# A change to a kernel

A Trainium2 kernel in raw Bass. Each change is traced through the code before it is run; then its result is given, and at the end why.

## The inputs

From the reference program:

~~~python
kernel_name = 'mk_metaformer_d1_conv_nchw256_0f2dba'
_drawn_inputs = setup_inputs
def setup_inputs(seed: int = 0):
    np.random.seed(seed)
    _w = jnp.asarray
    def _rec_inputs():
        import jax
        import jax.numpy as jnp
        _gk = jax.random.key(seed)
        x = -0.0009896 + 1 * jax.random.normal(jax.random.fold_in(_gk, 1), (2, 256, 56, 56), jnp.float32)
        return x
    x = _rec_inputs()
    def _L0_conv_setup():
        import jax, jax.numpy as jnp
        import numpy as np
        K = 7
        NH = 8
        def _window_start(L, k):
            i = jnp.arange(L)
            return jnp.clip(i - k // 2, 0, L - k)
        key = jax.random.key(seed)
        ks = jax.random.split(key, 5)
        B, C, H, W = (2, 256, 56, 56)
        return {'x': jax.random.normal(ks[0], (B, C, H, W), dtype=jnp.float32), 'w_qkv': jax.random.normal(ks[1], (3 * C, C), dtype=jnp.float32) * 0.02, 'b_qkv': jnp.zeros((3 * C,), dtype=jnp.float32), 'rpb': jax.random.normal(ks[2], (NH, 2 * K - 1, 2 * K - 1), dtype=jnp.float32) * 0.02, 'w_proj': jax.random.normal(ks[3], (C, C), dtype=jnp.float32) * 0.02, 'b_proj': jnp.zeros((C,), dtype=jnp.float32)}
    _L0_conv_all = _L0_conv_setup()
    _L0_conv_in = {k: v for k, v in _L0_conv_all.items() if k in ('w_qkv', 'b_qkv', 'rpb', 'w_proj', 'b_proj', )}
    del _L0_conv_all
    def _L0_ffn_setup():
        import jax, jax.numpy as jnp
        import numpy as np
        TOP_K = 2
        key = jax.random.key(seed)
        ks = jax.random.split(key, 4)
        B, L, D, H, E = (8, 4096, 256, 1024, 8)
        s = 0.02
        return {'x': jax.random.normal(ks[0], (B, L, D), jnp.float32), 'Wg': jax.random.normal(ks[1], (D, E), jnp.float32) * s, 'bg': jnp.zeros((E,), jnp.float32), 'W1': jax.random.normal(ks[2], (E, D, H), jnp.float32) * s, 'b1': jnp.zeros((E, H), jnp.float32), 'W2': jax.random.normal(ks[3], (E, H, D), jnp.float32) * s, 'b2': jnp.zeros((E, D), jnp.float32)}
    _L0_ffn_all = _L0_ffn_setup()
    _L0_ffn_in = {k: v for k, v in _L0_ffn_all.items() if k in ('Wg', 'bg', 'W1', 'b1', 'W2', 'b2', )}
    del _L0_ffn_all
    return {
        "x": x,
        "L0_conv_w_qkv": _L0_conv_in["w_qkv"],
        "L0_conv_b_qkv": _L0_conv_in["b_qkv"],
        "L0_conv_rpb": _L0_conv_in["rpb"],
        "L0_conv_w_proj": _L0_conv_in["w_proj"],
        "L0_conv_b_proj": _L0_conv_in["b_proj"],
        "L0_ffn_Wg": _L0_ffn_in["Wg"],
        "L0_ffn_bg": _L0_ffn_in["bg"],
        "L0_ffn_W1": _L0_ffn_in["W1"],
        "L0_ffn_b1": _L0_ffn_in["b1"],
        "L0_ffn_W2": _L0_ffn_in["W2"],
        "L0_ffn_b2": _L0_ffn_in["b2"],
    }
def setup_inputs(seed=0):
    import zlib
    import numpy as np
    out = dict(_drawn_inputs(seed))
    spreads = {'L0_conv_b_qkv': (0.0, 0.1),
     'L0_conv_b_proj': (0.0, 0.1),
     'L0_ffn_bg': (0.0, 0.1),
     'L0_ffn_b1': (0.0, 0.307),
     'L0_ffn_b2': (0.0, 0.1)}
    factors = {'L0_conv_w_qkv': 3.096, 'L0_conv_rpb': 28.237}
    for name, (base, spread) in spreads.items():
        noise = np.random.default_rng([zlib.crc32(name.encode()), seed]).standard_normal(out[name].shape)
        drawn = base * np.exp(spread * noise) if base else spread * noise
        out[name] = jnp.asarray(drawn.astype(out[name].dtype))
    for name, factor in factors.items():
        out[name] = (out[name] * factor).astype(out[name].dtype)
    return out
~~~

## The kernel

This version passes the check below. Parts that the changes do not touch are left out, as marked.

~~~python
import math
import concourse.bass as bass
from concourse import mybir
from contextlib import ExitStack
F32 = mybir.dt.float32
F16 = mybir.dt.float16
BF16 = mybir.dt.bfloat16
I32 = mybir.dt.int32
U32 = mybir.dt.uint32
ALU = mybir.AluOpType
ACT = mybir.ActivationFunctionType
AX = mybir.AxisListType
B, C, H, W = 2, 256, 56, 56
# ... lines 14 to 19 left out
QT = 112
# ... lines 21 to 24 left out
KEYS = KR * KCOL
BANDS = H // QR
COLS = W // QC
BAND = QR * W
GROUPS = TOKENS // BAND
TPG = BAND // QT
# ... lines 31 to 38 left out
E, FH = 8, 1024
HC = FH // 128
ST = 256
CHOICES = 2 * TOKENS
HT = ST // 2
NT = ((CHOICES + E * (HT - 1)) // HT + 1) // 2
PAIRS = E // 2
PAIR0 = NT - PAIRS - 3
# ... lines 47 to 49 left out
TAIL = C
ROW = TAIL + 1 + 2 * E
# ... lines 52 to 55 left out
WSCALE = 64.0
# ... lines 57 to 63 left out
def attention_tiles(nc, c):
    def sb(name, shape, dt):
        return c.enter_context(nc.sbuf_tensor("h_" + name, shape, dt))
    def sem(name):
        return c.enter_context(nc.semaphore("h_" + name))
# ... lines 69 to 84 left out
def k_part(src, s, r0, h):
    return src[:, 2 + h, bass.ds(s * H * W + r0 * W, KR * W)].rearrange("(h d) n -> d h n", d=HD)
def q_part(src, s, r, h):
    return src[:, h, bass.ds(s * H * W + r * BAND, BAND)].rearrange("(h d) n -> d h n", d=HD)
# ... lines 89 to 104 left out
def load_values(queue, ht, v_rows, s, t, r0):
    grid = v_rows.rearrange("(b h w) c -> b h w c", b=B, h=H)
    for j in range(2):
        queue.dma_start(ht["v"][:, t, j, :], grid[s, bass.ds(r0 + j * KC_ROWS, KC_ROWS), key_col(t):key_col(t) + KCOL, :]
                        ).then_inc(ht["v_in"][t], 16)
def stage_a(nc, x, wqkv, bqk, brow, rpb, w1, ident, rpb_pad, rpb_cols, qk_hi, qk_lo, v_rows, bias, w1s, ht, q_mask, k_mask,
            ident16, bproj, op):
    with ExitStack() as c:
        def sb(name, shape, dt):
            return c.enter_context(nc.sbuf_tensor(name, shape, dt))
        def sem(name):
            return c.enter_context(nc.semaphore(name))
# ... lines 117 to 126 left out
        xg = sb("a_x", [QT, 2, TPG, C], F32)
# ... lines 128 to 139 left out
        ps_q = c.enter_context(nc.psum_tensor("a_ps_q", [128, 4, 512], F32))
# ... lines 141 to 178 left out
        def w1_part(n, e, s):
            return w1s[:, bass.ds(e, 1), n, s * WCH:(s + 1) * WCH].rearrange("p a n -> p (a n)")
        with nc.Block() as block:
            @block.sync
            def _(sp):
                def load(s, tok):
                    sp.dma_start(xg[:, s], x[bass.ds(tok, BAND), :].rearrange("(t p) c -> p t c", p=QT)
                                 ).then_inc(x_in[s], 16)
                def load_w1(s, e):
                    sp.dma_start(w1_in[:, s], w1[:, bass.ds(e, 1), s * WCH:(s + 1) * WCH
                                                 ].rearrange("p a n -> p (a n)")).then_inc(w1_ld[s], 16)
                def step(s, tok, e, more):
# ... lines 191 to 197 left out
                    sp.dma_start(qk_hi[:, :, bass.ds(tok, BAND)], o_hi[:, s]).then_inc(stored_hi[s], 16)
                    sp.dma_start(qk_lo[:, :, bass.ds(tok, BAND)], o_lo[:, s]).then_inc(stored_lo[s], 16)
                    sp.wait_ge(v_out, s + 1)
                    sp.dma_start(v_rows[bass.ds(tok, BAND), :].rearrange("(t p) c -> p t c", p=QT),
# ... lines 202 to 233 left out
            def _(dve):
# ... lines 235 to 239 left out
                def normalise(s):
                    dve.wait_ge(x_in[s], 16)
                    dve.sem_inc(x_in[s], -16)
                    for t in range(TPG):
                        last = dve.bn_stats(st6[:, s, t, :], xg[:, s, t, :])
# ... lines 245 to 249 left out
                def scale(s):
# ... lines 251 to 255 left out
                    for t in range(TPG):
                        last = dve.tensor_scalar(xn[:, s, t, :], xg[:, s, t, :], st2[:, s, t, 0:1], rs[:, s, t:t + 1],
                                                 ALU.subtract, ALU.mult)
# ... lines 259 to 263 left out
                def step(s, ahead, last):
# ... lines 265 to 268 left out
                    for m in range(4):
# ... lines 270 to 272 left out
                        else:
                            low = dve.scalar_tensor_tensor(kept(o_lo, s, m), chunk(ps_q, m), b_qk[:, m:m + 1],
                                                           kept(o_hi, s, m), ALU.add, ALU.subtract)
# ... lines 276 to 294 left out
                def bias_rows():
                    link(dve.tensor_scalar(b_f[:, 0:C], b_f[:, 0:C], HD ** -0.5, None, ALU.mult), 1)
# ... lines 297 to 309 left out
                dve.tensor_scalar(w_f[:, :, 0:C], w_f[:, :, 0:C], HD ** -0.5, None, ALU.mult).then_inc(scaled, 1)
# ... lines 311 to 344 left out
            def _(act):
# ... lines 346 to 356 left out
                def w1_high(s, e):
                    act.wait_ge(w1_ld[s], 16)
                    act.sem_inc(w1_ld[s], -16)
                    act.activation(w1_part(0, e, s), w1_in[:, s], ACT.Copy, scale=WSCALE)
                def w1_scaled(s):
                    act.activation(w1_in[:, s], w1_in[:, s], ACT.Copy, scale=WSCALE).then_inc(w1_hi, 1)
# ... lines 363 to 448 left out
            def _(pe):
# ... lines 450 to 459 left out
                def step(s, last):
                    pe.wait_ge(xt_ok, 1)
                    pe.sem_inc(xt_ok, -1)
                    for m in range(4):
                        if m < 2:
                            pe.matmul(ps_q[:, m, 0:BAND], b_rows[:, m * 128:(m + 1) * 128], even[:, :], start=True, stop=False)
                        for n in range(3 * KC):
                            (w, xx), k = parts[n % 3], n // 3
                            mm = pe.matmul(ps_q[:, m, 0:BAND], w[:, k, m * 128:(m + 1) * 128], xx[:, s, k, :],
                                           start=n == 0 and m >= 2, stop=n == 3 * KC - 1)
                        mm.then_inc(q_ok, 1)
# ... lines 471 to 474 left out
                    for t in range(TPG):
                        out = ps_v[0:QT, t // 2, (t % 2) * C:(t % 2 + 1) * C]
                        pe.matmul(out, even[:, 0:QT], b_rows[:, C:2 * C], start=True, stop=False)
                        for n in range(3 * KC):
                            (w, xx), k = parts[n % 3], n // 3
                            mm = pe.matmul(out, xx[:, s, k, t * QT:(t + 1) * QT], w[:, k, 2 * C:3 * C],
                                           start=False, stop=n == 3 * KC - 1)
                        if t % 2:
                            mm.then_inc(v_ok, 1)
# ... lines 484 to 491 left out
def projection_rows(nc, c):
    def sb(name, shape, dt):
        return c.enter_context(nc.sbuf_tensor("p_" + name, shape, dt))
    return {
# ... lines 496 to 502 left out
        "b_ld": c.enter_context(nc.semaphore("p_b_ld")), "b_step": c.enter_context(nc.semaphore("p_b_step")),
    }
def opening(nc, c):
    def sb(name, shape, dt):
        return c.enter_context(nc.sbuf_tensor("o_" + name, shape, dt, side="right"))
    def sem(name):
        return c.enter_context(nc.semaphore("o_" + name))
# ... lines 510 to 526 left out
def stage_b(nc, qk_hi, qk_lo, v_rows, bias, q_mask, k_mask, ident16, attn, x, wproj, wg, bg, ident, consts, tri,
            tok_no, tile_consts, op, ht):
    with ExitStack() as c:
        def sb(name, shape, dt):
            return c.enter_context(nc.sbuf_tensor(name, shape, dt))
        def sem(name):
            return c.enter_context(nc.semaphore(name))
# ... lines 534 to 545 left out
        ps_s = c.enter_context(nc.psum_tensor("b_ps_s", [128, 4, 512], F32))
# ... lines 547 to 576 left out
        def store_half(queue, r, n, h):
            s, t = n // COLS, n % COLS
            queue.dma_start(tiles[s, bass.ds(r * COLS + t, 1), :, h * 128:(h + 1) * 128].rearrange("a q c -> (a q) c"),
# ... lines 580 to 582 left out
        with nc.Block() as block:
# ... lines 584 to 637 left out
            def _(pe):
# ... lines 639 to 642 left out
                def scores(j, opens):
# ... lines 644 to 649 left out
                    for u in range(2):
                        hp = 2 * (j % SPT) + u
                        for rows, q, k in ((128, q_st1, k_st1), (96, q_st2, k_st2)):
                            mm = pe.matmul(ps_s[:, j % 4, u * KEYS:(u + 1) * KEYS],
# ... lines 654 to 657 left out
                    mm.then_inc(s_ok, 1)
# ... lines 659 to 712 left out
            def _(dve):
                dve.wait_ge(clear, 1)
                def bias_and_max(j, u, off):
# ... lines 716 to 718 left out
                    dve.tensor_tensor_reduce(
                        out=s_sb[:, j % RING, u * KEYS:(u + 1) * KEYS].rearrange("p (r w) -> p r w", w=KCOL),
                        in0=ps_s[:, j % 4, u * KEYS:(u + 1) * KEYS].rearrange("p (r w) -> p r w", w=KCOL),
                        in1=bias[:, hp, y:y + KR, xx:xx + KCOL], scale=-1.0, scalar=3.0e38, op0=ALU.add, op1=ALU.min,
# ... lines 723 to 725 left out
                def pair(off, first, last):
# ... lines 727 to 739 left out
                    def normalise(n):
# ... lines 741 to 743 left out
                        for h in range(2):
                            lanes = slice(h * TQ, (h + 1) * TQ)
                            done = dve.tensor_tensor(
                                o_sb[lanes, n % COLS], heads(n)[lanes, :, h * HD:(h + 1) * HD],
                                inv[lanes, n % 2, :].rearrange("p (a b) -> p a b", b=1).to_broadcast([TQ, HP, HD]),
                                ALU.mult)
# ... lines 750 to 840 left out
def stage_c(nc, x, attn, w2, b1, b2, ident16, x1_out, slots_dram, spare, carry, w2s, keep, op):
    with ExitStack() as c:
        def sb(name, shape, dt):
            return c.enter_context(nc.sbuf_tensor(name, shape, dt))
        def sem(name):
            return c.enter_context(nc.semaphore(name))
# ... lines 847 to 869 left out
        past = sb("c_past", [1, NT, E], F32)
        move = sb("c_move", [1, NT, E], F32)
        start = sb("c_start", [1, NT], F32)
        pad_no = sb("c_pad_no", [1, E], I32)
        expert_f = sb("c_expert_f", [1, NT], F32)
# ... lines 875 to 884 left out
        tile_no = tc[0:1, E + 1:E + 1 + NT]
        full_at = tc[0:1, E + 1 + NT:E + 1 + NT + MAXT]
# ... lines 887 to 925 left out
        with nc.Block() as block:
            @block.sync
            def _(sp):
# ... lines 929 to 963 left out
                for e in range(E // 2):
                    row = sp.value_load(pad_no[0:1, e:e + 1], min_val=0, max_val=ROWS - ST)
                    sp.dma_start(slots_dram[bass.ds(row, ST), :], spare).then_inc(pad_in, 16)
# ... lines 967 to 1037 left out
            def _(act):
# ... lines 1039 to 1064 left out
                def high_w2(p):
                    act.wait_ge(w2_ld[p % 2], 16 * (p // 2 + 1))
                    act.activation(w2_part(0, p), w_in[:, p % 2], ACT.Copy, scale=WSCALE).then_inc(w2_hi, 1)
# ... lines 1068 to 1080 left out
                for e in range(E // 2, E):
                    row = act.value_load(pad_no[0:1, e:e + 1], min_val=0, max_val=ROWS - ST)
                    act.dma_start(slots_dram[bass.ds(row, ST), :], spare).then_inc(pad_in, 16)
            @block.gpsimd
            def _(pool):
                def send(i):
# ... lines 1087 to 1089 left out
                    for b in range(2 * groups(i)):
                        pool.indirect_dma_start(out=slots_dram, out_offset=bass.IndirectOffsetOnAxis(
                            ap=slot[:, s, b:b + 1], axis=0), in_=xs[:, s, b // 2, :], in_offset=None).then_inc(sent[s], 16)
# ... lines 1093 to 1097 left out
            def _(dve):
# ... lines 1099 to 1103 left out
                def residual(i):
# ... lines 1105 to 1110 left out
                    if n == GPS:
                        dve.tensor_tensor(x1[:, s].rearrange("p (b g) c -> p b (g c)", b=2), ps_p[:, :, :],
                                          x_sb[:, s].rearrange("p (b g) c -> p b (g c)", b=2), ALU.add).then_inc(add_ok, 1)
                    else:
                        dve.tensor_tensor(x1[:, s, 0:n, :].rearrange("p g c -> p (g c)"), ps_p[:, 0, 0:n * C],
                                          x_sb[:, s, 0:n, :].rearrange("p g c -> p (g c)"), ALU.add).then_inc(add_ok, 1)
# ... lines 1117 to 1123 left out
                def scales(i):
# ... lines 1125 to 1127 left out
                    dve.scalar_tensor_tensor(shift[:, s, 0:n], st2[:, s, 0:n, 0], -1.0, rs[:, s, 0:n], ALU.mult, ALU.mult
                                             ).then_inc(ab_ok, 1)
                def choose(i):
# ... lines 1131 to 1137 left out
                    lg, top = xs_f[:, r, 0:n, TAIL + 1:TAIL + 1 + E], xs_f[:, r, 0:n, TAIL + 1 + E:ROW]
                    if n < GPS:
                        dve.memset(hot[:, s, 2 * n, :], 0.0)
                    link(dve.tensor_tensor(lg, ps_g[:, 0:n * E].rearrange("p (g e) -> p g e", g=n),
                                           b_g[:, :].rearrange("p (a e) -> p a e", a=1).to_broadcast([128, n, E]), ALU.add))
# ... lines 1143 to 1152 left out
                def place(i):
# ... lines 1154 to 1157 left out
                    dve.tensor_tensor(pos[:, 0:n, :], ps_r[:, 0:n * E].rearrange("p (b e) -> p b e", e=E),
                                      carry[:, :].rearrange("p (a e) -> p a e", a=1).to_broadcast([128, n, E]), ALU.add)
                    link(dve.tensor_copy(xs[:, r, 0:n // 2, TAIL], tok_sb[:, begin(i):begin(i + 1)]))
                    dve.tensor_tensor(carry[:, :], ps_r[:, n * E:(n + 1) * E], carry[:, :], ALU.add).then_inc(pos_ok, 1)
                    link(dve.tensor_tensor(pos[:, 0:n, :], pos[:, 0:n, :], hot[:, s, 0:n, :], ALU.mult))
                    link(dve.tensor_reduce(row_f[:, 0:n], pos[:, 0:n, :], AX.X, ALU.add))
# ... lines 1164 to 1169 left out
                def low_w2(p):
                    dve.wait_ge(w2_hi, p + 1)
                    dve.scalar_tensor_tensor(w2_part(1, p), w_in[:, p % 2], WSCALE, w2_part(0, p), ALU.mult, ALU.subtract
                                             ).then_inc(w2_free, 1)
                def tables():
# ... lines 1175 to 1182 left out
                    link(dve.tensor_reduce(n_t[:, :], fill[:, :, :], AX.X, ALU.add))
                    link(dve.tensor_tensor_scan(n_end[:, 1:E + 1], ones[:, :], n_t[:, :], 0.0, ALU.mult, ALU.add))
                    link(dve.scalar_tensor_tensor(first[:, :], n_end[:, :], -float(ST), at_expert, ALU.mult, ALU.add))
                    link(dve.tensor_tensor(past[:, :, :], tile_no.rearrange("p (t a) -> p t a", a=1).to_broadcast([1, NT, E]),
                                           n_end[:, 1:E + 1].rearrange("p (a e) -> p a e", a=1).to_broadcast([1, NT, E]),
                                           ALU.is_ge))
                    link(dve.tensor_reduce(expert_f[:, :], past[:, :, 0:E - 1], AX.X, ALU.add))
                    dve.tensor_copy(keep["tile_expert"][:, :], expert_f[:, :])
                    link(dve.tensor_tensor(jump[:, :], first[:, 1:E + 1], first[:, 0:E], ALU.subtract))
                    link(dve.tensor_tensor(move[:, :, :], past[:, :, :], jump[:, :].rearrange("p (a e) -> p a e", a=1
                                                                                            ).to_broadcast([1, NT, E]),
                                           ALU.mult))
                    link(dve.tensor_reduce(start[:, :], move[:, :, :], AX.X, ALU.add))
                    link(dve.scalar_tensor_tensor(keep["row_no"][:, :], tile_no, float(ST), start[:, :], ALU.mult, ALU.add))
                    link(dve.tensor_scalar(keep["late_f"][:, :], keep["row_no"][0:1, 0:4], keep["early"][0:1, 0:1], -float(ST),
                                           ALU.subtract, ALU.is_gt))
                    dve.tensor_scalar(keep["late"][:, :], keep["late_f"][:, :], 1.0, None, ALU.add)
# ... lines 1200 to 1212 left out
def tables():
# ... lines 1214 to 1216 left out
    order = np.concatenate([np.arange(PAIR0), np.arange(NT - PAIRS, NT), np.arange(PAIR0, NT - PAIRS)])
# ... lines 1218 to 1222 left out
    spare[:, TAIL] = TOKENS + np.arange(ST)
# ... lines 1224 to 1227 left out
T_CONSTS = E + 1 + NT + MAXT + 2 * E
def stage_e(nc, slots_dram, out, w1s, w2s, keep, tc, cf):
    with ExitStack() as c:
        def sb(name, shape, dt):
            return c.enter_context(nc.sbuf_tensor(name, shape, dt))
        def sem(name):
            return c.enter_context(nc.semaphore(name))
        U = 4
        LOOPED = NT // U * U - 2 * U
        assert LOOPED + 2 <= PAIR0
        halves = range(PAIR0, PAIR0 + PAIRS)
        id_e, b1_sb, b2_sb = keep["id"], keep["b1"], keep["b2"]
        tile_expert, row_no = keep["tile_expert"], keep["row_no"]
        xg = sb("e_xg", [128, U, 2, ROW], I32)
# ... lines 1242 to 1245 left out
        y_f = sb("e_y_f", [128, 2, 2, C], F32)
        euler = sb("e_euler", [128, 2], F32)
        invert = sb("e_invert", [128, 2], F32)
        gap = sb("e_gap", [128, U, 2, 2], F32)
        ex = sb("e_ex", [128, 2], F32)
        gate = sb("e_gate", [128, U, 2], F32)
        y_sb = sb("e_y", [128, 2, 2, C], F32)
# ... lines 1253 to 1265 left out
        ps_h = c.enter_context(nc.psum_tensor("e_ps_h", [128, 4, 512], F32))
        ps_y = c.enter_context(nc.psum_tensor("e_ps_y", [128, 2, 512], F32))
        xg16 = xg[:, :, :, :].bitcast(F16)
        xg_f = xg[:, :, :, :].bitcast(F32)
        xg_in = [sem(f"e_xg_in{i}") for i in range(U)]
# ... lines 1271 to 1277 left out
        y_ok = sem("e_y_ok")
        yf_ok = sem("e_yf_ok")
        y_out = sem("e_y_out")
        y_free = sem("e_y_free")
        y_done = sem("e_y_done")
# ... lines 1283 to 1290 left out
        with nc.Block() as block:
            @block.sync
            def _(sp):
                def load(j, n, needs=None):
                    row = sp.value_load(row_no[0:1, bass.ds(n, 1)], min_val=0, max_val=ROWS - ST)
                    if needs is not None:
                        sp.wait_ge(drained, needs)
                    sp.dma_start(xg[:, j], slots_dram[bass.ds(row, ST), :].rearrange("(h p) c -> p h c", p=128)
                                 ).then_inc(xg_in[j], 16)
                for j in range(U):
                    needs = sp.value_load(keep["late"][0:1, j:j + 1], min_val=1, max_val=2)
                    load(j, j, needs)
                sp.wait_ge(drained, 2)
                with sp.Fori(0, LOOPED // U - 1) as i:
                    for j in range(U):
                        sp.wait_ge(xg_free, 1)
                        sp.sem_inc(xg_free, -1)
                        load(j, U * (i + 1) + j)
                sp.wait_ge(halves_ok, 2)
                for n in range(LOOPED, NT):
                    sp.wait_ge(xg_free, 1)
                    sp.sem_inc(xg_free, -1)
                    if n not in halves:
                        load(n % U, n)
                        continue
                    for h in range(2):
                        u = 2 * (n - PAIR0) + h
                        row = sp.value_load(half_row[0:1, u:u + 1], min_val=0, max_val=ROWS - HT)
                        sp.dma_start(xg[:, n % U, h], slots_dram[bass.ds(row, HT), :]).then_inc(xg_in[n % U], 16)
            @block.gpsimd
            def _(pool):
                def weigh(j):
                    pool.wait_ge(gap_ok, 1)
                    pool.sem_inc(gap_ok, -1)
                    pool.tensor_tensor(ex[:, :], gap[:, j, :, 0], gap[:, j, :, 1], ALU.add).then_inc(sum_ok, 1)
                    pool.wait_ge(sum_ok, 1)
                    pool.sem_inc(sum_ok, -1)
                    pool.tensor_tensor(ex[:, :], euler[:, :], ex[:, :], ALU.pow).then_inc(pow_ok, 1)
                    pool.wait_ge(pow_ok, 1)
                    pool.sem_inc(pow_ok, -1)
                    pool.tensor_scalar(ex[:, :], ex[:, :], 1.0, None, ALU.add).then_inc(sum_ok, 1)
                    pool.wait_ge(sum_ok, 1)
                    pool.sem_inc(sum_ok, -1)
                    pool.tensor_tensor(gate[:, j, :], ex[:, :], invert[:, :], ALU.pow).then_inc(gate_ok, 1)
                    pool.wait_ge(gate_ok, 1)
                    pool.sem_inc(gate_ok, -1)
                def send(j, n, apart=False):
                    s = j % 2
                    pool.wait_ge(yf_ok, 1)
                    pool.sem_inc(yf_ok, -1)
                    if n is not None:
                        pool.wait_ge(y_done, 32 * n)
                        pool.sem_inc(xg_free, 1)
                    for h in range(2):
                        last = pool.tensor_scalar(y_sb[:, s, h, :], y_f[:, s, h, :], gate[:, j, h:h + 1], None, ALU.mult)
                    last.then_inc(y_out, 1)
                    pool.wait_ge(y_out, 1)
                    pool.sem_inc(y_out, -1)
                    pool.sem_inc(y_free, 1)
                    for h in range(2):
                        if h and apart:
                            pool.wait_ge(y_done, 32 * n + 16)
                        pool.indirect_dma_start(out=out, out_offset=bass.IndirectOffsetOnAxis(
                            ap=xg[:, j, h, TAIL:TAIL + 1], axis=0), in_=y_sb[:, s, h, :], in_offset=None,
                            compute_op=ALU.add).then_inc(y_done, 16)
                pool.sem_inc(drained, 1)
                for i in range(EARLY, STEPS_C):
                    r = i % XS_RING
                    for b in range(2 * SIZES[i]):
                        pool.indirect_dma_start(out=slots_dram, out_offset=bass.IndirectOffsetOnAxis(
                            ap=keep["slot"][:, r, b:b + 1], axis=0), in_=keep["xs"][:, r, b // 2, :], in_offset=None
                            ).then_inc(sent, 16)
                pool.wait_ge(sent, 32 * sum(SIZES[EARLY:]))
                pool.sem_inc(drained, 1)
                pool.memset(euler[:, :], math.e)
                pool.memset(invert[:, :], -1.0).then_inc(gate_ok, 1)
                pool.wait_ge(gate_ok, 1)
                pool.sem_inc(gate_ok, -1)
                weigh(0)
                weigh(1)
                for j in range(U):
                    weigh((j + 2) % U)
                    send(j, j if j else None)
                with pool.Fori(1, LOOPED // U) as i:
# ... lines 1375 to 1384 stand in the diff
                def turn(m):
                    landed = 32 if m in halves else 16
                    pe.wait_ge(xg_in[m % U], landed)
                    pe.sem_inc(xg_in[m % U], -landed)
                    for h in range(2):
                        for q in range(4):
                            last = pe.transpose(ps_x[:, (4 * h + q) * 128:(4 * h + q + 1) * 128],
                                                xg16[:, m % U, h, q * 128:(q + 1) * 128], id_e[:, :])
                    last.then_inc(x_tr, 1)
                def up(m, e, first):
                    s = m % 2
                    pe.wait_ge(xt_ok, 1)
                    pe.sem_inc(xt_ok, -1)
                    for hc in range(HC):
                        if not first or hc >= 4:
                            pe.wait_ge(gs_ok, hc - 3 + (0 if first else HC))
                        n = 0
                        for k in range(KC):
                            for w, p in ((0, 0), (0, 1), (1, 0)):
                                a = k * FH + hc * 128
                                mm = pe.matmul(ps_h[:, hc % 4, 0:ST],
                                               w1s[:, bass.ds(e, 1), w, a:a + 128].rearrange("p a n -> p (a n)"),
                                               xt[:, s, :, 2 * p + k, :], start=n == 0, stop=n == 3 * KC - 1)
                                n += 1
                        mm.then_inc(h_ok, 1)
                    if not first:
                        pe.sem_inc(gs_ok, -HC)
                def up_halves(m, experts):
                    s = m % 2
                    pe.wait_ge(xt_ok, 1)
                    pe.sem_inc(xt_ok, -1)
                    for hc in range(HC):
                        pe.wait_ge(gs_ok, hc - 3 + HC)
                        for h, e in enumerate(experts):
                            n = 0
                            for k in range(KC):
                                for w, p in ((0, 0), (0, 1), (1, 0)):
                                    a = k * FH + hc * 128
                                    mm = pe.matmul(ps_h[:, hc % 4, h * HT:(h + 1) * HT],
                                                   w1s[:, bass.ds(e, 1), w, a:a + 128].rearrange("p a n -> p (a n)"),
                                                   xt[:, s, h, 2 * p + k, :], start=n == 0, stop=n == 3 * KC - 1)
# ... lines 1426 to 1443 stand in the diff
                    return pe.value_load(half_expert[0:1, u:u + 1], min_val=0, max_val=E - 1)
                turn(0)
                up(0, expert(0), True)
                turn(1)
                with pe.Fori(0, LOOPED // U) as i:
                    e = expert(U * i)
                    for j in range(U):
                        after = expert(U * i + j + 1)
                        up(j + 1, after, False)
                        turn(j + 2)
                        down(j, (e, e))
                        e = after
                e = expert(LOOPED)
                now = (e, e)
                pe.wait_ge(halves_ok, 2)
                for n in range(LOOPED, NT):
                    if n + 1 == NT:
                        pe.wait_ge(gs_ok, HC)
                    elif n + 1 in halves:
                        u = 2 * (n + 1 - PAIR0)
                        up_halves(n + 1, (expert_of_half(u), expert_of_half(u + 1)))
                        after = (expert_of_half(u), expert_of_half(u + 1))
                    else:
                        e = expert(n + 1)
                        after = (e, e)
# ... lines 1469 to 1475 stand in the diff
                for n in range(NT):
                    if n in halves:
                        if n == PAIR0:
                            act.wait_ge(halves_ok, 2)
                        u = 2 * (n - PAIR0)
                        experts = [act.value_load(half_expert[0:1, u + h:u + h + 1], min_val=0, max_val=E - 1) for h in range(2)]
                        for hc in range(HC):
                            act.wait_ge(h_ok, n * HC + hc + 1)
                            for h, e in enumerate(experts):
                                last = act.activation(gf[:, hc % 4, h * HT:(h + 1) * HT], ps_h[:, hc % 4, h * HT:(h + 1) * HT],
                                                      ACT.Gelu, bias=b1_sb[:, bass.ds(e * HC + hc, 1)], scale=1.0 / WSCALE)
                            last.then_inc(g_ok, 1)
                        continue
                    e = act.value_load(tile_expert[0:1, n:n + 1], min_val=0, max_val=E - 1)
                    for hc in range(HC):
                        act.wait_ge(h_ok, n * HC + hc + 1)
                        act.activation(gf[:, hc % 4, :], ps_h[:, hc % 4, 0:ST], ACT.Gelu,
                                       bias=b1_sb[:, bass.ds(e * HC + hc, 1)], scale=1.0 / WSCALE).then_inc(g_ok, 1)
            @block.vector
            def _(dve):
                def link(ins, n):
                    ins.then_inc(table_step, 1)
                    dve.wait_ge(table_step, n)
                def row8(ap):
                    return ap.rearrange("p (a e) -> p a e", a=1)
                def column8(ap):
                    return ap.rearrange("p (e a) -> p e a", a=1)
                def half_tables():
                    at_expert = tc[0:1, 0:E]
                    k = E + 1 + NT + MAXT
                    want, half_at = tc[0:1, k:k + E], tc[0:1, k + E:k + 2 * E]
                    dve.memset(ones[:, :], 1.0)
                    dve.scalar_tensor_tensor(begins[:, :], keep["n_t"][:, :], float(ST), at_expert, ALU.mult, ALU.add)
                    for q, src in enumerate((row_no, tile_expert)):
                        last = dve.tensor_copy(full_no[:, q, :].rearrange("p (t a) -> p t a", a=2),
                                               src[0:1, PAIR0:PAIR0 + PAIRS].rearrange("p (t a) -> p t a", a=1
                                                                                       ).to_broadcast([1, PAIRS, 2]))
                    link(dve.scalar_tensor_tensor(rest[:, :], keep["n_t"][:, :], -float(ST), keep["cnt"][:, :],
                                                  ALU.mult, ALU.add), 1)
                    dve.tensor_tensor(full_no[:, 0, :], full_no[:, 0, :], half_at, ALU.add)
                    link(dve.tensor_scalar(some[:, :], rest[:, :], 0.0, None, ALU.is_gt), 2)
                    link(dve.tensor_tensor_scan(count[:, :], ones[:, :], some[:, :], 0.0, ALU.mult, ALU.add), 3)
                    link(dve.tensor_tensor(count[:, :], count[:, :], some[:, :], ALU.mult), 4)
                    link(dve.tensor_tensor(pick[:, :, :], row8(count[:, :]).to_broadcast([1, E, E]),
                                           column8(want).to_broadcast([1, E, E]), ALU.is_equal), 5)
                    dve.tensor_reduce(taken[:, :], pick[:, :, :], AX.X, ALU.add)
                    dve.tensor_tensor(pick_no[:, 0], pick[:, :, :], row8(begins[:, :]).to_broadcast([1, E, E]), ALU.mult)
                    link(dve.tensor_tensor(pick_no[:, 1], pick[:, :, :], row8(cf[0:1, 0:E]).to_broadcast([1, E, E]), ALU.mult), 6)
                    dve.tensor_scalar(taken[:, :], taken[:, :], -1.0, 1.0, ALU.mult, ALU.add)
                    link(dve.tensor_reduce(half_no[:, :, :], pick_no[:, :, :, :], AX.X, ALU.add), 7)
                    link(dve.tensor_tensor(full_no[:, :, :], full_no[:, :, :],
                                           row8(taken[:, :]).to_broadcast([1, 2, E]), ALU.mult), 8)
                    for q, dst in enumerate((half_row, half_expert)):
                        dve.tensor_tensor(dst[:, :], full_no[:, q, :], half_no[:, q, :], ALU.add).then_inc(halves_ok, 1)
                def take_x(m, n, apart=False):
                    j, s = m % U, m % 2
                    if apart:
                        u = 2 * (n - PAIR0)
                        experts = [dve.value_load(half_expert[0:1, u + h:u + h + 1], min_val=0, max_val=E - 1) for h in range(2)]
                    else:
                        e = dve.value_load(tile_expert[0:1, bass.ds(n, 1)], min_val=0, max_val=E - 1)
                        experts = (e, e)
                    dve.wait_ge(x_tr, 1)
                    dve.sem_inc(x_tr, -1)
                    dve.tensor_copy(xt[:, s].rearrange("p h q n -> p (h q n)").bitcast(I32), ps_x[:, :].bitcast(I32)
                                    ).then_inc(xt_ok, 1)
                    for h in range(2):
                        last = dve.tensor_scalar(gap[:, j, h, :], xg_f[:, j, h, TAIL + 1 + E:TAIL + 3 + E],
                                                 xg_f[:, j, h, bass.ds(experts[h] + (TAIL + 1), 1)], 80.0, ALU.subtract, ALU.min)
                    last.then_inc(gap_ok, 1)
                def split(s):
                    for hc in range(HC):
                        dve.wait_ge(g_ok, hc + 1)
                        dve.tensor_copy(g_hi[:, s, hc, :], gf[:, hc % 4, :]).then_inc(hi_ok, 1)
                        dve.wait_ge(hi_ok, hc + 1)
                        dve.tensor_tensor(g_lo[:, s, hc, :], gf[:, hc % 4, :], g_hi[:, s, hc, :], ALU.subtract
                                          ).then_inc(gs_ok, 1)
                    dve.sem_inc(g_ok, -HC)
                    dve.sem_inc(hi_ok, -HC)
                def take_y(j, n, begins, apart=False):
                    s = j % 2
                    if apart:
                        u = 2 * (n - PAIR0)
                        experts = [dve.value_load(half_expert[0:1, u + h:u + h + 1], min_val=0, max_val=E - 1) for h in range(2)]
                    else:
                        e = dve.value_load(tile_expert[0:1, bass.ds(n, 1)], min_val=0, max_val=E - 1)
                    dve.wait_ge(y_ok, 1)
                    dve.sem_inc(y_ok, -1)
                    if not begins:
                        dve.wait_ge(y_free, 1)
                        dve.sem_inc(y_free, -1)
                    if apart:
                        for h in range(2):
                            last = dve.scalar_tensor_tensor(
                                y_f[:, s, h], ps_y[:, s, h * C:(h + 1) * C], 1.0 / WSCALE,
                                b2_sb[:, bass.ds(experts[h], 1), :].rearrange("p a c -> p (a c)"), ALU.mult, ALU.add)
                        last.then_inc(yf_ok, 1)
                        return
                    dve.scalar_tensor_tensor(y_f[:, s], ps_y[:, s, :].rearrange("p (h c) -> p h c", h=2),
                                             1.0 / WSCALE, b2_sb[:, bass.ds(e, 1), :].to_broadcast([128, 2, C]),
                                             ALU.mult, ALU.add).then_inc(yf_ok, 1)
                half_tables()
                take_x(0, 0)
                split(0)
                take_x(1, 1)
                for j in range(U):
                    split(1 - j % 2)
                    take_x(j + 2, j + 2)
                    take_y(j, j, j < 2)
                with dve.Fori(1, LOOPED // U) as i:
                    for j in range(U):
                        split(1 - j % 2)
# ... lines 1588 to 1599 stand in the diff
def masks():
    import numpy as np
    q = np.zeros((32, QR, W), np.float16)
    for i in range(QR):
        q[i, i, :] = 1
    for w in range(W):
        q[QR + w % MODC, :, w] = 1
    k = np.full((3, 32, KR, W), NEG, np.float16)
    for cls, r in enumerate((0, 1, BANDS - 1)):
        r0 = QR * r + row_offset(r)
        for i in range(QR):
            s = min(max(QR * r + i - HALF, 0), H - WIN) - r0
            k[cls, i, s:s + WIN, :] = 0
    for w in range(W):
        a, b = col_windows(w)
        k[:, QR + w % MODC, :, a:b] = 0
    return q.reshape(32, QR, COLS, QC).transpose(0, 1, 3, 2).reshape(32, BAND), k.reshape(3, 32, KR * W)
def program(nc, t, out):
    def scratch(name, shape, dt):
        return nc.dram_tensor(name, shape, dt, kind="Internal").ap()
    qk_hi = scratch("qk_hi", [128, 4, TOKENS], F16)
    qk_lo = scratch("qk_lo", [128, 4, TOKENS], F16)
    v_rows = scratch("v_rows", [TOKENS, VROW], F16)
    rpb_pad = scratch("rpb_pad", [NH, PAD_R, PAD_C], F32)
    rpb_cols = scratch("rpb_cols", [QC, NH, PAD_R, BIAS_C], F32)
    attn = scratch("attn", [TOKENS, C], F32)
    slots = scratch("slots", [ROWS, ROW], I32)
    with ExitStack() as c:
        w1s = c.enter_context(nc.sbuf_tensor("w1s", [128, E, 2, EW], F16))
        op = projection_rows(nc, c)
        o = c.enter_context(ExitStack())
        with ExitStack() as d:
            bias = d.enter_context(nc.sbuf_tensor("bias", [2 * TQ, HP, BIAS_R, BIAS_C], F32))
            ht = attention_tiles(nc, d)
            stage_a(nc, t["x"], t["wqkv"], t["bqk"], t["brow"], t["rpb"], t["w1"], t["ident"], rpb_pad, rpb_cols,
                    qk_hi, qk_lo, v_rows, bias, w1s, ht, t["q_mask"], t["k_mask"], t["ident16"], t["bproj"], op)
            op.update(opening(nc, o))
            stage_b(nc, qk_hi, qk_lo, v_rows, bias, t["q_mask"], t["k_mask"], t["ident16"], attn, t["x_tiles"], t["wproj"],
                    t["wg"], t["bg"], t["ident"], t["route"], t["tri"], t["tok_no"], t["tiles"], op, ht)
        w2s = c.enter_context(nc.sbuf_tensor("w2s", [128, E, 2, EW], F16))
        carry = c.enter_context(nc.sbuf_tensor("carry", [128, E], F32))
        keep = {n: c.enter_context(nc.sbuf_tensor(f"keep_{n}", shape, dt)) for n, shape, dt in (
            ("id", [128, 128], F16), ("b1", [128, E * HC], F32), ("b2", [128, E, C], F32),
            ("tile_expert", [1, NT], I32), ("row_no", [1, NT], I32), ("n_t", [1, E], F32), ("cnt", [1, E], F32),
            ("xs", [128, XS_RING, GPS, ROW], I32), ("slot", [128, XS_RING, 2 * GPS], I32), ("early", [1, 1], F32),
            ("late", [1, 4], I32), ("late_f", [1, 4], F32))}
        stage_c(nc, t["x_tiles"], attn, t["w2"], t["b1"], t["b2"], t["ident16"], out, slots, t["spare"], carry, w2s, keep, op)
        o.close()
        stage_e(nc, slots, out, w1s, w2s, keep, op["tc"], op["cf"])
def kernel(**inputs):
    import ml_dtypes
    import numpy as np
    import concourse.bacc as bacc
    from concourse.bass_utils import run_bass_kernel_spmd as run
    rows = np.transpose(inputs["x"], (0, 2, 3, 1))
    q_mask, k_mask = masks()
    paired = 2 * C + np.arange(C).reshape(2, HP, HD).transpose(1, 0, 2).reshape(-1)
    order = np.concatenate([np.arange(2 * C), paired])
    route, tiles, tri, spare, tok_no = tables()
    arrays = {
        "x": rows.reshape(TOKENS, C),
        "x_tiles": rows.reshape(B, BANDS, QR, COLS, QC, C).transpose(0, 1, 3, 2, 4, 5).reshape(TOKENS, C),
        "wqkv": inputs["L0_conv_w_qkv"][order].T.reshape(KC, 128, 3 * C).transpose(1, 0, 2),
        "bqk": inputs["L0_conv_b_qkv"][:2 * C].reshape(4, 128).T,
        "brow": np.concatenate([inputs["L0_conv_b_qkv"][:C], inputs["L0_conv_b_qkv"][order][2 * C:]]).reshape(1, 2 * C),
        "rpb": inputs["L0_conv_rpb"],
        "wproj": inputs["L0_conv_w_proj"].T.reshape(KC, 128, C).transpose(1, 0, 2),
        "bproj": inputs["L0_conv_b_proj"].reshape(1, C),
        "wg": inputs["L0_ffn_Wg"].reshape(KC, 128, E).transpose(1, 0, 2),
        "bg": inputs["L0_ffn_bg"].reshape(1, E),
        "w1": inputs["L0_ffn_W1"].reshape(E, KC, 128, FH).transpose(2, 0, 1, 3).reshape(128, E, EW),
        "b1": inputs["L0_ffn_b1"].reshape(E * HC, 128).T,
        "w2": inputs["L0_ffn_W2"].reshape(E, HC, 128, C).transpose(2, 0, 1, 3).reshape(128, E, EW),
        "b2": inputs["L0_ffn_b2"].reshape(1, E * C),
        "ident": np.eye(128, dtype=np.float32),
        "ident16": np.eye(128, dtype=np.float16),
        "q_mask": q_mask,
        "k_mask": k_mask,
        "route": route,
        "tiles": tiles,
# ... lines 1680 to 1692 left out
~~~

## The check

Each version is built for the chip and then run in the instruction-level simulator with its race detector on. The run must end, and the outputs must be finite and agree with the reference within bounds. A version can fail by a data race, a semaphore race, a deadlock, NaN or inf, wrong values, a read of memory that it has not written, or a refusal by the build. The simulator fills memory that was never written with NaN and refuses most reads of bytes that still belong to an earlier tile. The race detector takes semaphore waits and drains, with what follows from them, as order. Queue order serves between TensorE's matmuls and transposes, except in the row-tile case below; on another engine it does not order a compute instruction's write after an earlier compute instruction's read, whatever the distance. It also counts as data races, when nothing orders them, two engines on one PSUM bank and 32-partition quadrant, reads included; two matmuls from different row tiles of one tiling mode into one bank and quadrant; and two Pool instructions in which different Q7 cores both read or both write the same 16 partitions, the cores being counted from each operand's start partition. A wait on an engine's compute instruction covers its earlier compute instructions. Most reads of SBUF or PSUM bytes last written under another tensor's name are refused, padding included.

## Change 1, to the kernel above

~~~diff
--- before.py
+++ after.py
@@ -1375,10 +1375,21 @@
                     for j in range(U):
                         weigh((j + 2) % U)
                         send(j, U * i + j)
-                for n in range(LOOPED, NT):
+                for n in range(LOOPED, NT - 1):
                     if n + 2 < NT:
                         weigh((n + 2) % U)
                     send(n % U, n, n in halves)
+                j = (NT - 1) % U
+                for h in range(2):
+                    pool.wait_ge(yf_ok, h + 1)
+                    pool.tensor_scalar(y_sb[:, j % 2, h, :], y_f[:, j % 2, h, :], gate[:, j, h:h + 1], None, ALU.mult
+                                       ).then_inc(y_out, 1)
+                    pool.wait_ge(y_out, h + 1)
+                    if h == 0:
+                        pool.wait_ge(y_done, 32 * (NT - 1))
+                    pool.indirect_dma_start(out=out, out_offset=bass.IndirectOffsetOnAxis(
+                        ap=xg[:, j, h, TAIL:TAIL + 1], axis=0), in_=y_sb[:, j % 2, h, :], in_offset=None,
+                        compute_op=ALU.add).then_inc(y_done, 16)
                 pool.wait_ge(y_done, 32 * NT)
             @block.tensor
             def _(pe):
@@ -1426,18 +1437,19 @@
                                     n += 1
                         mm.then_inc(h_ok, 1)
                     pe.sem_inc(gs_ok, -HC)
-                def down(m, experts):
+                def down(m, experts, apart=False):
                     s = m % 2
                     for h in range(2):
                         n = 0
                         for hc in range(HC):
                             for g, w in ((g_hi, 0), (g_hi, 1), (g_lo, 0)):
                                 a = hc * C
-                                mm = pe.matmul(ps_y[:, s, h * C:(h + 1) * C], g[:, s, hc, h * 128:(h + 1) * 128],
+                                mm = pe.matmul(ps_h[:, 0, 0:C] if apart and h else ps_y[:, s, h * C:(h + 1) * C], g[:, s, hc, h * 128:(h + 1) * 128],
                                                w2s[:, bass.ds(experts[h], 1), w, a:a + C].rearrange("p a n -> p (a n)"),
                                                start=n == 0, stop=n == 3 * HC - 1)
                                 n += 1
-                    mm.then_inc(y_ok, 1)
+                        if h or apart:
+                            mm.then_inc(y_ok, 1)
                 def expert(n):
                     return pe.value_load(tile_expert[0:1, bass.ds(n, 1)], min_val=0, max_val=E - 1)
                 def expert_of_half(u):
@@ -1469,7 +1481,7 @@
                         up(n + 1, e, False)
                     if n + 2 < NT:
                         turn(n + 2)
-                    down(n, now)
+                    down(n, now, n + 1 == NT)
                     now = after
             @block.scalar
             def _(act):
@@ -1588,12 +1600,19 @@
                         take_x(j + 2, U * i + j + 2)
                         take_y(j, U * i + j, False)
                 dve.wait_ge(halves_ok, 2)
-                for n in range(LOOPED, NT):
-                    if n + 1 < NT:
-                        split((n + 1) % 2)
+                for n in range(LOOPED, NT - 1):
+                    split((n + 1) % 2)
                     if n + 2 < NT:
                         take_x((n + 2) % U, n + 2, n + 2 in halves)
                     take_y(n % U, n, False, n in halves)
+                s = (NT - 1) % U % 2
+                e = dve.value_load(tile_expert[0:1, NT - 1:NT], min_val=0, max_val=E - 1)
+                dve.wait_ge(y_free, 1)
+                for h in range(2):
+                    dve.wait_ge(y_ok, h + 1)
+                    dve.scalar_tensor_tensor(y_f[:, s, h], ps_h[:, 0, 0:C] if h else ps_y[:, s, 0:C], 1.0 / WSCALE,
+                                             b2_sb[:, bass.ds(e, 1), :].rearrange("p a c -> p (a c)"), ALU.mult, ALU.add
+                                             ).then_inc(yf_ok, 1)
 def col_windows(q):
     s = min(max(q - HALF, 0), W - WIN)
     return s, s + WIN
~~~

### Trace

1. The diff, in order.
 - Pool tail: the loop stops at `NT - 1`; the last tile is multiplied and sent per half, using `yf_ok`, `y_out`, `y_done`, `y_f`, `gate`, `y_sb`, `xg`. It no longer touches `xg_free` or `y_free`.
 - PE `down`: with `apart`, half 1 goes to `ps_h[:, 0, 0:C]`, and `y_ok` is incremented per half.
 - PE tail: `apart` is true for `n + 1 == NT`.
 - DVE tail: the loop stops at `NT - 1`; the last tile waits `y_free` once and `y_ok` twice, and increments `yf_ok` twice.

2. Constants. TOKENS = 2·56·56 = 6272 and CHOICES = 12544. (12544 + 8·127)//128 = 13560//128 = 105, and (105 + 1)//2 = 53, so NT = 53. PAIR0 = 46, halves are 46 to 49, and LOOPED = 52 - 8 = 44, which meets the assertion 44 + 2 <= 46. The last tile is 52: slot 52 % 4 = 0, parity 0, outside `halves`. One expert for both halves is therefore right, and loading `tile_expert[0:1, 52:53]` matches the PE's `now = (e, e)`.

3. PE trips. For n = 44, `apart` is false and only h = 1 executes `mm.then_inc(y_ok, 1)`, as before. Tile 51 is the same. For n = 52, h = 0 ends 24 matmuls (8·3) into `ps_y[:, 0, 0:C]` and gives one increment; h = 1 ends 24 into `ps_h[:, 0, 0:C]` and gives another. Each chain has its own `start` and `stop`. C = 256 fp32 is 1024 bytes, inside a 2 KiB bank.

4. Is `ps_h` bank 0 free when half 1 starts? Its last reader is ACT on tile 52, hc = 4. Before `down(52)`, PE runs `pe.wait_ge(gs_ok, HC)`. `up(52)` took off tile 51's eight with `pe.sem_inc(gs_ok, -HC)`, so reaching 8 requires all eight splits of tile 52. Each split follows `dve.wait_ge(g_ok, hc + 1)`, which follows the ACT read. The chain ACT, DVE, PE orders the overwrite. The earlier writer is PE itself, and the Trainium skill's PSUM page says matmul writes land in issue order. The new `start=True` clears only bits of a bank whose groups have all been consumed.

5. Is `ps_y` bank 0 free for half 0? Its last reader is DVE `take_y(50)`, executed in trip n = 50. `split(0)` for tile 52 comes in trip n = 51, later on DVE. A wait on its `gs_ok` covers the earlier read. Bank 1 may still be read by `take_y(51)` while PE writes bank 0 of `ps_y` or bank 0 of `ps_h`; all are different banks.

6. Does DVE read half 0 while PE writes the same bank? Half 0 is in `ps_y` bank 0, and PE's remaining 24 matmuls write `ps_h` bank 0. The separate destination removes a bank conflict that two halves in one bank would have had under the PSUM page's collision rule. DVE reads `ps_h` bank 0 only after `y_ok` reaches 2, when PE has finished. ACT has no accesses left after tile 52's activations.

7. Values of `y_ok`. Before the final section DVE has taken one for each of tiles 0 to 51. PE may already have incremented for half 0 while DVE still handles tile 51, but the first available increment is always that of `down(51)`, since one engine issues them in order. DVE's own -1 precedes the new waits. Afterwards 1 means half 0 and 2 means both. No subtraction separates the two waits, so levels 1 and 2 are unambiguous.

8. `y_free` and `y_f`. Takes 2 to 51 consumed 50. Sends 0 to 49 supply those, so the new `dve.wait_ge(y_free, 1)` requires send 50, which is the prior reader of `y_f[:, 0]`. Its increment follows the wait on `y_out`, so both Pool reads are complete. A single wait covers both halves. Send 51 can lift the value to 2 without changing what level 1 implies. DVE then writes `y_f[:, 0, 1]` while Pool reads `y_f[:, 0, 0]`: disjoint bytes.

9. `yf_ok` on Pool. Sends 0 to 51 each subtract one. Then 1 comes from half 0 and 2 from half 1, both DVE increments in order. Pool reads half h only after level h + 1, so neither read runs ahead of its write.

10. Could the early multiply overwrite `y_sb[:, 0]` while DMA reads it? The wait for 32·52 now stands after the first multiply, which is suspicious. The preceding reader of parity 0 is tile 50. Send 51 waited `y_done >= 32 * 51` = 1632, which is exactly everything issued by tiles 0 to 50, so those DMAs finished completely. Tile 51 reads `y_sb[:, 1]`. Both new writes are ordered.

11. `y_out` stands at 0 after send 51. The first multiply makes it 1 and is waited for; the second makes it 2 and is waited for. Each DMA source is therefore complete, including across Q7 cores. `gate[:, 0]` for tile 52 came from `weigh(0)` at n = 50, whose last `gate_ok` was waited for. Pool reads SBUF only.

12. Accumulation into `out`. The DMA page warns that an overlapping accumulate loses a write. Half 0 waits for `y_done >= 1664`, every increment of tiles 0 to 51. Half 1 follows without another wait, but tile 52 has one expert, so its token rows are distinct; padding uses `TOKENS + np.arange(ST)`, also distinct. The former send for this tile also issued both halves without a wait between. The final wait is 32·53 = 1696, the total of both new increments and all prior ones.

13. Does losing one `xg_free` starve SP? SP takes 10·4 + 9 = 49. Sends 1 to 51 provide 51. The last load needs only the 49th, from send 49, so no deadlock arises. The indices in `xg[:, 0]` stay intact because no load follows tile 52.

14. Operand check. The DVE form has one PSUM input `[128, 256]`, one SBUF bias row `[128, 256]` and an fp32 SBUF output, all starting at partition 0. Removing the DVE guard `n + 1 < NT` changes nothing for n up to 51. No storage is added.

15. Weighing: the riskiest new access is half 1 writing `ps_h` bank 0, closed by `pe.wait_ge(gs_ok, HC)`. The early `y_sb` write is next, closed by send 51's wait for 1632. Counts and values match the former tail, so the forecast is that the version passes.

Verdict before the run: it passes the check (chance of passing: 91 in 100).

### Result

The version passed the check.

## Why change 1 passed

A near version failed with a data race:

~~~text
PsumBankConflict: PSUM bank conflict (core 0): DVE READ(e_ps_y) and the earlier PE WRITE(e_ps_y) both use PSUM bank 5, partitions 0-31, and nothing orders them: the earlier instruction is PE instruction #11826 and engine DVE is only synchronized with PE instructions through #11805.
Prior Instruction I-15693 :  PE Matmult out=[dt.float32@e_ps_y_set+256:[[1024, 128], [1, 256]]] in=[dt.float16@w2s_set:R[PE_tmp_15659][[32768, 128], [1, 256]], dt.float16@e_g_lo_set+1664:[[4096, 128], [1, 128]]] start_tensor_calc=False stop_tensor_calc=False tile_size=(128, 128) tile_position=(0, 0) 
[cut]
~~~

From that version to this one:

~~~diff
--- before.py
+++ after.py
@@ -1445,5 +1445,5 @@
                             for g, w in ((g_hi, 0), (g_hi, 1), (g_lo, 0)):
                                 a = hc * C
-                                mm = pe.matmul(ps_y[:, s, h * C:(h + 1) * C], g[:, s, hc, h * 128:(h + 1) * 128],
+                                mm = pe.matmul(ps_h[:, 0, 0:C] if apart and h else ps_y[:, s, h * C:(h + 1) * C], g[:, s, hc, h * 128:(h + 1) * 128],
                                                w2s[:, bass.ds(experts[h], 1), w, a:a + C].rearrange("p a n -> p (a n)"),
                                                start=n == 0, stop=n == 3 * HC - 1)
@@ -1611,5 +1611,5 @@
                 for h in range(2):
                     dve.wait_ge(y_ok, h + 1)
-                    dve.scalar_tensor_tensor(y_f[:, s, h], ps_y[:, s, h * C:(h + 1) * C], 1.0 / WSCALE,
+                    dve.scalar_tensor_tensor(y_f[:, s, h], ps_h[:, 0, 0:C] if h else ps_y[:, s, 0:C], 1.0 / WSCALE,
                                              b2_sb[:, bass.ds(e, 1), :].rearrange("p a c -> p (a c)"), ALU.mult, ALU.add
                                              ).then_inc(yf_ok, 1)
~~~

The risk lies in handing over half 0 before half 1 is computed. PE raises `y_ok` after the first chain of `down(52, ...)`. DVE then reads `ps_y[:, s, 0:C]` while PE runs 24 more matmuls.

In the near version those matmuls wrote `ps_y[:, s, h * C:(h + 1) * C]`, the other 1 KiB of the same 2 KiB bank. Its message names that pair: a DVE read of `e_ps_y` and a PE `Matmult` to `e_ps_y_set+256`, both in PSUM bank 5, partitions 0-31, unordered. The Trainium skill's PSUM page gives the rule: two engines on one bank and quadrant collide, even on disjoint columns.

Here `ps_h[:, 0, 0:C] if apart and h` sends half 1 to another bank, and DVE reads that one only after `dve.wait_ge(y_ok, h + 1)` reaches 2.

The borrowed bank is free by then. `pe.wait_ge(gs_ok, HC)` needs all eight splits of tile 52. Each split follows `dve.wait_ge(g_ok, hc + 1)`, hence ACT's read of `ps_h`. For earlier tiles the single `y_ok` after both halves kept DVE off the bank.

On a chip. No chip run of this version is shown, and a pass in the simulator leaves that open.

The trace in hindsight. The forecast was right. Steps 4 and 6 decided it: the bank is free, and the reader and writer use different banks. Step 12 is false in "Half 1 follows without another wait": Pool waits for `yf_ok` at 2 and `y_out` at 2 between the two DMAs. What is absent is a wait on `y_done`, and the argument from distinct rows stands. The recounts of 53 tiles, 49 `xg_free` takes by SP, 51 `xg_free` increments, 1632, 1664 and 1696 hold. The pass settles in the simulator the doubts about early reuse of `y_sb`, the two-level `y_ok` and `yf_ok` counts, and the two unsequenced accumulates. The accumulate step leans on the row layout, whose building lines are partly left out.

To carry over. When a change hands part of a PSUM result to another engine while TensorE continues, check that the remaining matmuls write another bank or quadrant, and that every earlier reader of a borrowed bank is behind a wait.
